# A change to a kernel

A Trainium2 kernel in Tile for eight cores. Each change is traced through the code before it is run; then its result is given, and at the end why.

## The inputs

From the reference program:

~~~python
kernel_name = 'mk_vit_tower_d1_tok_img1024_r4_cdf952'
~~~

The reference program's inputs, by name, type and shape, before any split over the cores:

~~~text
x: bfloat16 [16, 3, 256, 256]
L0_tok_scharr: bfloat16 [2, 1, 3, 3]
L0_attn_W_dq: bfloat16 [256, 64]
L0_attn_W_uq: bfloat16 [64, 256]
L0_attn_W_dkv: bfloat16 [256, 64]
L0_attn_W_uk: bfloat16 [64, 256]
L0_attn_W_uv: bfloat16 [64, 256]
L0_attn_W_o: bfloat16 [256, 256]
L0_ffn_weight: bfloat16 [256, 256]
~~~

## The kernel

This version passes the check below.

~~~python
import concourse.bass as bass
import concourse.tile as tile
from concourse import mybir
from concourse.libnrt import PhysicalAddress
from concourse.replica_groups import get_dma_mask_from_physical, logical_to_physical_core_id
F32 = mybir.dt.float32
F16 = mybir.dt.float16
BF16 = mybir.dt.bfloat16
ALU = mybir.AluOpType
ACT = mybir.ActivationFunctionType
AX = mybir.AxisListType.X
GRAY = (0.2989, 0.587, 0.114)
EPS = 1e-5
def input_shard_spec():
    return {"x": (("core_a", "core_b", "hbm"), None, None, None)}
def kernel(tc, ins, outs):
    nc = tc.nc
    x = ins["x"]
    out = outs[0]
    scharr = ins["L0_tok_scharr"]
    with (
        tc.sbuf_pool(name="const", bufs=1) as cp,
        tc.sbuf_pool(name="work", bufs=2) as wp,
        tc.sbuf_pool(name="pt", bufs=4) as ptp,
        tc.psum_pool(name="ps1", bufs=2) as ps1,
        tc.psum_pool(name="ps2", bufs=3) as ps2,
        tc.psum_pool(name="psm", bufs=1) as psm,
    ):
        with tc.manual_schedule():
            kb = cp.tile([128, 18], BF16, name="kb")
            nc.sync.dma_start(
                out=kb[:],
                in_=scharr[:, :, :, :].rearrange("e o y x -> (o e y x)").unsqueeze(0).broadcast_to([128, 18]),
            )
            X = cp.tile([128, 2, 2, 3, 256], BF16, name="X")
            Wd = cp.tile([128, 2, 2, 64], BF16, name="Wd")
            WU = cp.tile([128, 512], BF16, name="WU")
            Wo = cp.tile([128, 2, 256], BF16, name="Wo")
            Wf = cp.tile([128, 2, 256], BF16, name="Wf")
            def load_x(b):
                for r in range(2):
                    nc.sync.dma_start(
                        out=X[:, b, r],
                        in_=x[b, :, r * 128 : (r + 1) * 128, :].rearrange("c p w -> p c w"),
                    )
            load_x(0)
            nc.sync.dma_start(out=Wd[:, :, 0], in_=ins["L0_attn_W_dq"][:, :].rearrange("(t p) d -> p t d", p=128))
            nc.sync.dma_start(out=Wd[:, :, 1], in_=ins["L0_attn_W_dkv"][:, :].rearrange("(t p) d -> p t d", p=128))
            nc.sync.dma_start(out=WU[0:64, 0:256], in_=ins["L0_attn_W_uq"][:, :])
            nc.sync.dma_start(out=WU[64:128, 0:256], in_=ins["L0_attn_W_uk"][:, :])
            nc.sync.dma_start(out=WU[64:128, 256:512], in_=ins["L0_attn_W_uv"][:, :])
            load_x(1)
            nc.sync.dma_start(out=Wf[:], in_=ins["L0_ffn_weight"][:, :].rearrange("(t p) d -> p t d", p=128))
            nc.sync.dma_start(out=Wo[:], in_=ins["L0_attn_W_o"][:, :].rearrange("(t p) d -> p t d", p=128))
            pid = nc.sync.partition_id()
            warm = cp.tile([128, 1], F32, name="warm")
            nc.vector.memset(warm[:], 1.0)
            nc.scalar.activation(out=warm[:], in_=warm[:], func=ACT.Exp)
            zt = cp.tile([128, 512], BF16, name="zt")
            nc.gpsimd.memset(zt[:].bitcast(F32), 0.0)
            idf = cp.tile([128, 128], F32, name="idf")
            nc.gpsimd.memset(idf[:], 1.0)
            nc.gpsimd.affine_select(
                out=idf[:], in_=idf[:], pattern=[[1, 128]], compare_op=ALU.is_equal, fill=0.0,
                base=0, channel_multiplier=-1,
            )
            band = cp.tile([128, 3, 132], F16, name="band")
            nc.gpsimd.memset(band[:], 1.0)
            for dy in range(3):
                nc.gpsimd.affine_select(
                    out=band[:, dy], in_=band[:, dy], pattern=[[1, 132]], compare_op=ALU.is_equal,
                    fill=0.0, base=-3 + dy, channel_multiplier=-1,
                )
            G = cp.tile([128, 2, 2, 258], F16, name="G")
            nc.gpsimd.memset(G[:, :, :, 0:1], 0.0)
            nc.gpsimd.memset(G[:, :, :, 257:258], 0.0)
            T = cp.tile([128, 6, 386], F16, name="T")
            nc.vector.memset(T[:], 0.0)
            idb = cp.tile([128, 128], BF16, name="idb")
            idh = cp.tile([128, 128], F16, name="idh")
            nc.vector.tensor_copy(out=idb[:], in_=idf[:])
            nc.vector.tensor_copy(out=idh[:], in_=idf[:])
            pm = cp.tile([128, 2], F32, name="pm")
            cst = cp.tile([128, 2], F32, name="cst")
            for par in range(2):
                nc.vector.reduce_sum(
                    out=pm[:, par : par + 1], in_=idf[:].rearrange("p (j a c) -> p j a c", a=2, c=16)[:, :, par, :],
                    axis=mybir.AxisListType.XY,
                )
                nc.vector.reduce_sum(
                    out=cst[:, par : par + 1], in_=idf[:].rearrange("p (j c) -> p j c", c=32)[:, :, 16 - 16 * par], axis=AX
                )
            sel = cp.tile([128, 2, 128], F16, name="sel")
            ones = cp.tile([128, 256], F16, name="ones")
            crow = cp.tile([128, 2, 128], F16, name="crow")
            kbf = cp.tile([128, 2, 3, 3], F32, name="kbf")
            nc.vector.tensor_scalar(
                out=kbf[:].rearrange("p e y x -> p (e y x)"), in0=kb[:], scalar1=0.5, scalar2=None, op0=ALU.mult
            )
            P0 = cp.tile([128, 6, 132], F16, name="P0")
            P1 = cp.tile([128, 6, 132], F16, name="P1")
            P2 = cp.tile([128, 6, 132], F16, name="P2")
            def tap(dy, i, P, eng):
                k = kbf[:, i // 3, dy, i % 3 : i % 3 + 1]
                if eng is nc.scalar:
                    eng.activation(out=P[:, i], in_=band[:, dy], func=ACT.Copy, scale=k)
                else:
                    eng.tensor_scalar(out=P[:, i], in0=band[:, dy], scalar1=k, scalar2=None, op0=ALU.mult)
            def join_taps(e, last):
                i = slice(3 * e, 3 * e + 3)
                if last:
                    nc.vector.tensor_tensor(out=T[:, i, 128:260], in0=P0[:, i], in1=P1[:, i], op=ALU.add)
                else:
                    nc.vector.tensor_tensor(out=P1[:, i], in0=P1[:, i], in1=P2[:, i], op=ALU.add)
            t0 = [wp.tile([128, 2, 256], F32, name="t0") for b in range(2)]
            t1 = [wp.tile([128, 2, 256], F32, name="t1") for b in range(2)]
            def gray0(b, r):
                nc.scalar.mul(out=t0[b][:, r], in_=X[:, b, r, 0], mul=GRAY[0])
            def gray1(b, r):
                nc.vector.scalar_tensor_tensor(
                    out=t1[b][:, r], in0=X[:, b, r, 1], scalar=GRAY[1], in1=t0[b][:, r], op0=ALU.mult, op1=ALU.add
                )
            def gray2(b, r):
                nc.vector.scalar_tensor_tensor(
                    out=G[:, b, r, 1:257], in0=X[:, b, r, 2], scalar=GRAY[2], in1=t1[b][:, r], op0=ALU.mult,
                    op1=ALU.add,
                )
            def conv(b, gap=None):
                E = ps1.tile([128, 2, 512], F32, name="E", tag="s1")
                for e in range(2):
                    for r in range(2):
                        for dx in range(3):
                            nc.tensor.matmul(
                                E[:, r, e * 256 : e * 256 + 256], lhsT=T[:, e * 3 + dx, 130:258],
                                rhs=G[:, b, r, dx : dx + 256], start=(e == 0 and dx == 0), stop=False,
                                skip_group_check=True,
                            )
                if gap is not None:
                    gap()
                for e in range(2):
                    for dx in range(3):
                        last = e == 1 and dx == 2
                        nc.tensor.matmul(
                            E[:, 0, e * 256 : e * 256 + 256], lhsT=T[0:32, e * 3 + dx, 2:130],
                            rhs=G[0:32, b, 1, dx : dx + 256], start=False, stop=last, skip_group_check=True,
                        )
                        nc.tensor.matmul(
                            E[:, 1, e * 256 : e * 256 + 256], lhsT=T[96:128, e * 3 + dx, 258:386],
                            rhs=G[96:128, b, 0, dx : dx + 256], start=False, stop=last, skip_group_check=True,
                            tile_position=(96, 0),
                        )
                return E
            h = [cp.tile([128, 2, 256], F16, name=f"h{b}") for b in range(2)]
            hT = [None, None]
            QT, KT = [None] * 2, [None] * 2
            eps = cp.tile([128, 1], F32, name="eps")
            nc.vector.memset(eps[:], EPS)
            nhalf = cp.tile([128, 2], F32, name="nhalf")
            nc.vector.memset(nhalf[:], -0.5)
            def rstd(mv, tag):
                ve = wp.tile([128, 2], F32, name=f"ve{tag}")
                rs = wp.tile([128, 2], F32, name=f"rs{tag}")
                nc.vector.tensor_scalar(out=ve[:], in0=mv[:, :, 1], scalar1=EPS, scalar2=None, op0=ALU.add)
                nc.gpsimd.tensor_tensor(out=rs[:], in0=ve[:], in1=nhalf[:], op=ALU.pow)
                return rs
            def absolute(b, E, am, r):
                nc.scalar.activation(out=am[0][:, r], in_=E[:, r], func=ACT.Abs)
            def edge_tiles():
                return (
                    wp.tile([128, 2, 512], F16, name="a"), wp.tile([128, 2, 6], F32, name="st"),
                    wp.tile([128, 2, 2], F32, name="mv"),
                )
            def edge(b, am, r):
                nc.vector.tensor_tensor(out=h[b][:, r], in0=am[0][:, r, 0:256], in1=am[0][:, r, 256:512], op=ALU.add)
            def stat(src, am, r):
                nc.vector.bn_stats(out=am[1][:, r], in_=src[:, r])
            def aggr(am):
                for r in range(2):
                    nc.vector.bn_aggr(out=am[2][:, r], in_=am[1][:, r])
            def norm(b, am, rs):
                mv = am[2]
                hn = wp.tile([128, 2, 256], F16, name="hn")
                for r in range(2):
                    nc.vector.tensor_scalar(
                        out=hn[:, r], in0=h[b][:, r], scalar1=mv[:, r, 0:1], scalar2=rs[:, r : r + 1],
                        op0=ALU.subtract, op1=ALU.mult,
                    )
                return hn
            def transpose_h(b, hn):
                QT[b] = wp.tile([128, 2, 256], F16, name="QT")
                KT[b] = wp.tile([128, 2, 2, 256], F16, name="KT")
                hT[b] = wp.tile([128, 2, 2, 128], F16, name="hT")
                if b == 0:
                    tpt = []
                    for r in range(2):
                        tps = ps2.tile([128, 2, 128], F16, name="tps", tag="s2")
                        for t in range(2):
                            nc.tensor.transpose(tps[:, t], hn[:, r, t * 128 : (t + 1) * 128], idh[:])
                        tpt.append(tps)
                    nc.scalar.copy(out=hT[b][:, :, 0], in_=tpt[0][:])
                    nc.vector.tensor_copy(out=hT[b][:, :, 1], in_=tpt[1][:])
                else:
                    tps = ps2.tile([128, 2, 2, 128], F16, name="tps", tag="s2")
                    for r in range(2):
                        for t in range(2):
                            nc.tensor.transpose(tps[:, t, r], hn[:, r, t * 128 : (t + 1) * 128], idh[:])
                    nc.scalar.copy(out=hT[b][:], in_=tps[:])
            qkt = {}
            def project_q(b, gs, pool, tag):
                bank = pool.tile([128, 2, 256], F32, name=f"q{tag}", tag=tag)
                for g in gs:
                    qkt[b, g, 0] = bank
                    for t in range(2):
                        nc.tensor.matmul(
                            bank[:, g], lhsT=WQ[:, t, g * 128 : g * 128 + 128],
                            rhs=hT[b][:, t].rearrange("p r c -> p (r c)"), start=(t == 0), stop=(t == 1),
                        )
            def project_k(b, g, pool, tag, pars=(0, 1)):
                bank = pool.tile([128, 2, 256], F32, name=f"k{tag}", tag=tag)
                for i, par in enumerate(pars):
                    qkt[b, g, 1, par] = bank
                    o = bank[:, par]
                    nc.tensor.matmul(
                        o, lhsT=crow[:, par], rhs=ones[:], start=(i == 0), stop=False, skip_group_check=True
                    )
                    for t in range(2):
                        nc.tensor.matmul(
                            o, lhsT=WK[:, t, par, g * 128 : g * 128 + 128],
                            rhs=hT[b][:, t].rearrange("p r c -> p (r c)"), start=False, stop=(t == 1),
                            skip_group_check=True,
                        )
            def take_q(b, gs, eng=None):
                i = slice(gs[0], gs[-1] + 1)
                if eng is nc.vector:
                    eng.tensor_copy(out=QT[b][:, i], in_=qkt[b, gs[0], 0][:, i])
                else:
                    nc.scalar.copy(out=QT[b][:, i], in_=qkt[b, gs[0], 0][:, i])
            def take_k(b, g, pars=(0, 1), eng=None):
                i = slice(pars[0], pars[-1] + 1)
                if eng is nc.vector:
                    eng.tensor_copy(out=KT[b][:, g, i], in_=qkt[b, g, 1, pars[0]][:, i])
                else:
                    nc.scalar.copy(out=KT[b][:, g, i], in_=qkt[b, g, 1, pars[0]][:, i])
            def project_v(b):
                vps = ps2.tile([128, 2, 256], F32, name="vps", tag="s2")
                for r in range(2):
                    for t in range(2):
                        nc.tensor.matmul(
                            vps[:, r], lhsT=hT[b][:, t, r], rhs=WV[:, t], start=(t == 0), stop=(t == 1)
                        )
                qkt[b] = vps
            def take_v(b):
                nc.scalar.copy(out=VA[b][:, :, :, 0:16], in_=qkt[b][:].rearrange("p r (h d) -> p r h d", d=16))
            quad = lambda n: (n // 4, (n // 2) % 2, n % 2)
            s1t, s2t, mxt, r2t, ptt, ont = {}, {}, {}, {}, {}, {}
            Osb = [wp.tile([128, 2, 256], F16, name="Osb") for b in range(2)]
            def row_mm(o, lhsT, rhs, j, start, stop):
                nc.tensor.matmul(
                    o, lhsT=lhsT, rhs=rhs, start=start, stop=stop, skip_group_check=True, tile_position=(32 * j, 0)
                )
            diag = lambda ap: ap.rearrange("p (a c) -> p a c", c=128)[:, 0:3:2]
            def p1(n, half):
                b, g, par = quad(n)
                s1t[n, half] = ps1.tile([128, 2, 512], F32, name="s1", tag="s1")
                heads = [(2 * half + i, s1t[n, half][:, i, 0:384]) for i in range(2)]
                for j, o in heads:
                    rows = slice(32 * j, 32 * j + 32)
                    row_mm(diag(o), MQ[rows, 0], MK[rows], j, True, False)
                for j, o in heads:
                    rows = slice(32 * j, 32 * j + 32)
                    row_mm(o[:, 0:128], QT[b][rows, g, 0:128], KT[b][rows, g, par, 0:128], j, False, False)
                for j, o in heads:
                    rows = slice(32 * j, 32 * j + 32)
                    row_mm(o[:, 128:384], QT[b][rows, g, 128:256], KT[b][rows, g, par], j, False, True)
            def p2(n, half, wide=False):
                b, g, par = quad(n)
                if half == 0:
                    ptt[n] = ptp.tile([128, 4, 384], F16, name="PT")
                if wide:
                    s2w = ps1.tile([128, 2, 512], F32, name="s1", tag="s1")
                    heads = [(2 * half + i, s2w[:, i, 0:384]) for i in range(2)]
                else:
                    heads = [
                        (2 * half + i, ps2.tile([128, 512], F32, name="s2", tag="s2")[:, 0:384]) for i in range(2)
                    ]
                for j, o in heads:
                    rows = slice(32 * j, 32 * j + 32)
                    row_mm(diag(o), MK[rows, 0], MQ[rows], j, True, False)
                    row_mm(o[:, 0:256], KT[b][rows, g, par, 0:128], r2t[n][rows], j, False, False)
                    row_mm(o[:, 256:384], KT[b][rows, g, par, 128:256], r2t[n][rows, 128:256], j, False, True)
                s2t[n, half] = s2w[:, :, 0:384] if wide else heads
            def exps(n, half):
                if isinstance(s2t[n, half], list):
                    for j, o in s2t[n, half]:
                        nc.scalar.activation(out=ptt[n][:, j], in_=o, func=ACT.Exp, scale=64.0)
                else:
                    nc.scalar.activation(
                        out=ptt[n][:, 2 * half : 2 * half + 2], in_=s2t[n, half], func=ACT.Exp, scale=64.0
                    )
            def reduce(n, half):
                if half == 0:
                    mxt[n] = wp.tile([128, 4, 3], F32, name="mx")
                nc.vector.tensor_reduce(
                    out=mxt[n][:, 2 * half : 2 * half + 2],
                    in_=s1t[n, half][:, :, 0:384].rearrange("p s (a c) -> p s a c", c=128), axis=AX, op=ALU.max,
                    negate=True,
                )
            def negmax(n):
                c = 16 - 16 * (n % 2)
                nm = NM[n % 4]
                mx = mxt[n]
                nc.vector.tensor_copy(out=nm[:, 0, :, c], in_=mx[:, :, 0])
                nc.vector.tensor_tensor(out=nm[:, 1, :, c], in0=mx[:, :, 1], in1=mx[:, :, 2], op=ALU.min)
            def nt(n, mnt=None):
                b, g, par = quad(n)
                mnt = mb[:, 256:512] if mnt is None else mnt
                nc.tensor.matmul(
                    mnt, lhsT=sel[:, par], rhs=QT[b][:, g], start=True, stop=False, skip_group_check=True
                )
                for q in range(2):
                    nc.tensor.matmul(
                        mnt[:, q * 128 : q * 128 + 128], lhsT=NM[n % 4][:, q].rearrange("p a c -> p (a c)"),
                        rhs=idh[:], start=False, stop=True, skip_group_check=True,
                    )
                r2t[n] = wp.tile([128, 256], F16, name="R2")
                nc.scalar.copy(out=r2t[n][:], in_=mnt)
            def hold():
                for i in range(3):
                    nc.tensor.matmul(
                        mb[:, 0:120], lhsT=zt[:, 0:128], rhs=zt[:, 0:120], start=True, stop=True,
                        skip_group_check=True,
                    )
            mvt = {}
            def av(n, dummies=True, tile=None):
                b, g, par = quad(n)
                PT = ptt[n]
                mv = mb if tile is None else tile
                if len(mv.shape) == 3:
                    mvt[n] = mv[:, :, 384:452].rearrange("p q (j d) -> p q j d", j=4)
                else:
                    mvt[n] = mv[:, 0:136].rearrange("p (q j d) -> p q j d", q=2, j=4)
                if dummies:
                    hold()
                for j in range(4):
                    hg = g * 8 + 2 * j + par
                    nc.tensor.matmul(
                        mvt[n][:, 0, j], lhsT=PT[:, j, 0:128], rhs=VA[b][:, 0, hg], start=True, stop=True,
                        skip_group_check=True,
                    )
                    nc.tensor.matmul(
                        mvt[n][:, 1, j], lhsT=PT[:, j, 128:256], rhs=VA[b][:, 0, hg], start=True, stop=False,
                        skip_group_check=True,
                    )
                    nc.tensor.matmul(
                        mvt[n][:, 1, j], lhsT=PT[:, j, 256:384], rhs=VA[b][:, 1, hg], start=False,
                        stop=True, skip_group_check=True,
                    )
            rct = {}
            def recip(n):
                rct[n] = wp.tile([128, 2, 4], F32, name="rc")
                nc.vector.reciprocal(out=rct[n][:], in_=mvt[n][:, :, :, 16])
            def post(n):
                b, g, par = quad(n)
                if par == 0:
                    ont[n // 2] = wp.tile([128, 2, 4, 2, 16], F16, name="On")
                nc.vector.tensor_tensor(
                    out=ont[n // 2][:, :, :, par], in0=mvt[n][:, :, :, 0:16],
                    in1=rct[n][:].unsqueeze(3).broadcast_to([128, 2, 4, 16]), op=ALU.mult,
                )
            def otrans(u, eng=None, ops=None):
                b, g = u // 2, u % 2
                if ops is None:
                    ops = ps2.tile([128, 2, 128], F16, name="ops", tag="s2")[:]
                for q in range(2):
                    nc.tensor.transpose(ops[:, q], ont[u][:, q].rearrange("p j a c -> p (j a c)"), idh[:])
                copy = nc.scalar.copy if eng is None else eng.tensor_copy
                copy(out=Osb[b][:, g], in_=ops.rearrange("p a c -> p (a c)"))
            Ys = [None, None]
            ppt = {}
            def wo(b, g):
                if g == 0:
                    ppt[b] = ps2.tile([128, 2, 256], F32, name="pp", tag="s2")
                for q in range(2):
                    nc.tensor.matmul(
                        ppt[b][:, q], lhsT=Osb[b][:, g, q * 128 : q * 128 + 128], rhs=Woh[:, g],
                        start=(g == 0 and q == 0), stop=(g == 1), skip_group_check=True,
                    )
            bk = [{}, {}]
            def back_tiles(b):
                v = bk[b]
                v["h2"] = wp.tile([128, 2, 256], F16, name="h2")
                v["st"] = wp.tile([128, 2, 6], F32, name="stb")
                v["mv"] = wp.tile([128, 2, 2], F32, name="mvb")
                v["rs"] = wp.tile([128, 2], F32, name="rsb")
                v["nT"] = wp.tile([128, 2, 2, 128], F16, name="nT")
                Ys[b] = [wp.tile([128, 256], BF16, name=f"Y{q}") for q in range(2)]
            def back_psum(b):
                if b == 0:
                    bk[b]["tp"] = ps2.tile([128, 2, 2, 128], F16, name="tp0", tag="s2")
                else:
                    bk[b]["pp"] = [ps2.tile([128, 256], F32, name="pp1", tag="s2") for q in range(2)]
            def transpose_wo(tr):
                wt = tr[:, 0:256].bitcast(F16).rearrange("p (t c) -> p t c", t=2)
                for t in range(2):
                    for g in range(2):
                        nc.tensor.transpose(
                            wt[:, t, g * 128 : g * 128 + 128], Woh[:, g, t * 128 : t * 128 + 128], idh[:]
                        )
                return wt
            def compose_wo():
                ws = ps1.tile([128, 2, 512], F32, name="ws", tag="s1")[:, 0].rearrange("p (g c) -> p g c", g=2)
                for g in range(2):
                    for t in range(2):
                        nc.tensor.matmul(
                            ws[:, g], lhsT=WoT[:, t, g * 128 : g * 128 + 128], rhs=ST[:, t],
                            start=(g == 0 and t == 0), stop=(t == 1), skip_group_check=True,
                        )
                return ws
            def transpose_raw(tr):
                hp = tr[:, 256:512].bitcast(F16).rearrange("p (t r c) -> p t r c", t=2, r=2)
                for r in range(2):
                    for t in range(2):
                        nc.tensor.transpose(hp[:, t, r], h[1][:, r, t * 128 : (t + 1) * 128], idh[:])
                return hp
            def ffn_tile(b):
                bk[b]["fp"] = ps1.tile([128, 2, 512], F32, name="fp", tag="s1")[:, 0].rearrange("p (q c) -> p q c", q=2)
            def ffn_part(lhs, rhs, first, last):
                for q in range(2):
                    for t in range(2) if rhs is ST else (last,):
                        nc.tensor.matmul(
                            bk[1]["fp"][:, q], lhsT=lhs[:, t, q * 128 : q * 128 + 128], rhs=rhs[:, t],
                            start=(first and q == 0 and t == 0), stop=(last == 1), skip_group_check=True,
                        )
            def residual():
                for q in range(2):
                    nc.tensor.matmul(
                        bk[1]["pp"][q][:], lhsT=idh[:], rhs=h[1][:, q], start=True, stop=False, skip_group_check=True
                    )
            def wo1(g):
                for q in range(2):
                    nc.tensor.matmul(
                        bk[1]["pp"][q][:], lhsT=Osb[1][:, g, q * 128 : q * 128 + 128], rhs=Woh[:, g], start=False,
                        stop=(g == 1), skip_group_check=True,
                    )
            def back_h2(b, q):
                nc.vector.tensor_tensor(out=bk[b]["h2"][:, q], in0=ppt[b][:, q], in1=h[b][:, q], op=ALU.add)
            def back_t(b, q):
                for t in range(2):
                    nc.tensor.transpose(
                        bk[b]["tp"][:, q, t], bk[b]["h2"][:, q, t * 128 : (t + 1) * 128], idh[:]
                    )
            def back_nt(b, q, copy):
                copy(out=bk[b]["nT"][:, q], in_=bk[b]["tp"][:, q])
            def back_stats(b, q):
                v = bk[b]
                nc.vector.bn_stats(out=v["st"][:, q], in_=v["h2"][:, q])
            def back_rstd(b):
                v = bk[b]
                for q in range(2):
                    nc.vector.bn_aggr(out=v["mv"][:, q], in_=v["st"][:, q])
                ve = wp.tile([128, 2], F32, name="veb")
                nc.vector.tensor_scalar(out=ve[:], in0=v["mv"][:, :, 1], scalar1=EPS, scalar2=None, op0=ALU.add)
                nc.gpsimd.tensor_tensor(out=v["rs"][:], in0=ve[:], in1=nhalf[:], op=ALU.pow)
            def back_root(q):
                v = bk[1]
                nc.vector.bn_aggr(out=v["mv"][:, q], in_=v["st"][:, q])
                sd = wp.tile([128, 1], F32, name="sd")
                nc.scalar.activation(out=sd[:], in_=v["mv"][:, q, 1:2], func=ACT.Sqrt, bias=eps[:])
                return sd
            def back_ffn(b, q):
                for t in range(2):
                    nc.tensor.matmul(
                        bk[b]["fp"][:, q], lhsT=bk[b]["nT"][:, q, t], rhs=ST[:, t], start=(t == 0), stop=(t == 1)
                    )
            def back_y(b, q):
                v = bk[b]
                nc.vector.scalar_tensor_tensor(
                    out=Ys[b][q][:], in0=v["fp"][:, q], scalar=v["rs"][:, q : q + 1], in1=v["h2"][:, q], op0=ALU.mult,
                    op1=ALU.add,
                )
            wz = psm.tile([128, 512], F32, name="wz", tag="mb")
            def spin(n):
                for i in range(n):
                    nc.tensor.matmul(wz[:], lhsT=zt[:, 0:128], rhs=zt[:], start=True, stop=True)
            spin(12)
            for i in range(6):
                tap(1, i, P1, nc.vector)
            for i in range(4):
                tap(2, i, P2, nc.gpsimd)
            for i in range(2):
                tap(0, i, P0, nc.scalar)
            gray0(0, slice(0, 1))
            tap(0, 2, P0, nc.scalar)
            gray0(0, slice(1, 2))
            for i in range(4, 6):
                tap(2, i, P2, nc.scalar)
            for i in range(3, 6):
                tap(0, i, P0, nc.scalar)
            gray1(0, slice(0, 1))
            gray2(0, slice(0, 1))
            gray1(0, slice(1, 2))
            gray2(0, slice(1, 2))
            join_taps(0, False)
            join_taps(1, False)
            join_taps(0, True)
            join_taps(1, True)
            nc.vector.tensor_tensor(out=pm[:], in0=pm[:], in1=cst[:], op=ALU.add)
            for par in range(2):
                nc.vector.tensor_scalar(
                    out=sel[:, par], in0=idh[:], scalar1=pm[:, par : par + 1], scalar2=None, op0=ALU.mult
                )
            nc.gpsimd.memset(crow[:], 0.0)
            nc.gpsimd.memset(ones[:], 1.0)
            for par in range(2):
                nc.gpsimd.memset(
                    crow[0:1, par].rearrange("p (j c) -> p j c", c=32)[:, :, 16 - 16 * par : 17 - 16 * par], 1.0
                )
            WK = cp.tile([128, 2, 2, 256], F16, name="WK")
            nc.gpsimd.memset(WK[:].bitcast(F32), 0.0)
            mf = cp.tile([128, 2, 4, 32], BF16, name="mf")
            for side, (tail, fills) in enumerate(
                (
                    (0.0, (2.0**-49, 2.0**-16, 2.0**17, 2.0**50, 0.0)),
                    (-(2.0**70), (-(2.0**27), -(2.0**-6), -(2.0**-39), -(2.0**-72), 0.0)),
                )
            ):
                nc.gpsimd.memset(mf[:, side], tail)
                for n, fill in enumerate(fills):
                    nc.gpsimd.affine_select(
                        out=mf[:, side], in_=mf[:, side], pattern=[[0, 4], [-4, 32]], compare_op=ALU.is_ge, fill=fill,
                        base=-(4 - n), channel_multiplier=1,
                    )
            NM = [cp.tile([128, 2, 4, 32], F16, name=f"NM{i}") for i in range(4)]
            for i in range(4):
                nc.gpsimd.memset(NM[i][:].bitcast(F32), 0.0)
            VA = [cp.tile([128, 2, 16, 17], F16, name=f"VA{b}") for b in range(2)]
            for b in range(2):
                nc.gpsimd.memset(VA[b][:, :, :, 16:17], 1.0)
            tp = ps2.tile([128, 2, 128], BF16, name="tp", tag="s2")
            for t in range(2):
                nc.tensor.transpose(tp[:, t], Wd[:, t].rearrange("p a d -> p (a d)"), idb[:])
            WdT = cp.tile([128, 2, 128], BF16, name="WdT")
            nc.scalar.copy(out=WdT[:], in_=tp[:])
            WQ = cp.tile([128, 2, 256], F16, name="WQ")
            WV = cp.tile([128, 2, 256], F16, name="WV")
            E0 = conv(0)
            wq = ps2.tile([128, 2, 256], F32, name="wq", tag="s2")
            wk = [ps2.tile([128, 512], F32, name="wk", tag="s2") for t in range(2)]
            for t in range(2):
                nc.tensor.matmul(wk[t][:], lhsT=WdT[64:128, t], rhs=WU[64:128], start=True, stop=True)
            for t in range(2):
                nc.tensor.matmul(wq[:, t], lhsT=WdT[0:64, t], rhs=WU[0:64, 0:256], start=True, stop=True)
            gray0(1, slice(0, 1))
            gray0(1, slice(1, 2))
            sg0 = cp.tile([128, 2, 256], F16, name="sg0")
            sg = cp.tile([128, 2, 256], F16, name="sg")
            sgs = cp.tile([128, 2], F32, name="sgs")
            for r in range(2):
                gray1(1, slice(r, r + 1))
                gray2(1, slice(r, r + 1))
            nc.vector.tensor_scalar(out=sg0[:], in0=Wf[:], scalar1=0.0, scalar2=None, op0=ALU.is_lt)
            mps = ps2.tile([128, 2, 128], BF16, name="mps", tag="s2")
            def transpose_mask():
                for side in range(2):
                    nc.tensor.transpose(mps[:, side], mf[:, side].rearrange("p a c -> p (a c)"), idb[:])
            E1 = conv(1, transpose_mask)
            MQ = cp.tile([128, 2, 128], BF16, name="MQ")
            MK = cp.tile([128, 2, 128], BF16, name="MK")
            ST = cp.tile([128, 2, 256], F16, name="ST")
            def sign(ob):
                nc.vector.scalar_tensor_tensor(
                    out=sg[:, ob], in0=Wf[:, ob], scalar=0.0, in1=sg0[:, ob], op0=ALU.is_gt, op1=ALU.subtract,
                    accum_out=sgs[:, ob : ob + 1],
                )
            def center_sign():
                nc.gpsimd.tensor_scalar(out=sgs[:], in0=sgs[:], scalar1=1.0 / 256.0, scalar2=None, op0=ALU.mult)
                for ob in range(2):
                    nc.gpsimd.tensor_scalar(
                        out=sg[:, ob], in0=sg[:, ob], scalar1=sgs[:, ob : ob + 1], scalar2=None, op0=ALU.subtract
                    )
            def transpose_sign():
                sps = ps2.tile([128, 2, 2, 128], F16, name="sps", tag="s2")
                for ib in range(2):
                    for ob in range(2):
                        nc.tensor.transpose(sps[:, ib, ob], sg[:, ob, ib * 128 : (ib + 1) * 128], idh[:])
                nc.scalar.copy(out=ST[:], in_=sps[:].rearrange("p a b c -> p a (b c)"))
            am0, am1 = edge_tiles(), edge_tiles()
            for r in range(2):
                absolute(0, E0, am0, r)
            sign(0)
            heads = lambda ap: ap.rearrange("p (n a c) -> p n a c", a=2, c=16)
            for par in range(2):
                for t in range(2):
                    nc.scalar.copy(
                        out=heads(WK[:, t, par])[:, :, par], in_=heads(wk[t][:, 0:256])[:, :, par]
                    )
            for t in range(2):
                nc.scalar.copy(out=WV[:, t], in_=wk[t][:, 256:512])
            nc.scalar.mul(out=WQ[:], in_=wq[:], mul=0.25 / 64)
            edge(0, am0, 0)
            stat(h[0], am0, 0)
            edge(0, am0, 1)
            stat(h[0], am0, 1)
            aggr(am0)
            rs0 = rstd(am0[2], "a")
            nc.vector.tensor_copy(out=MQ[:], in_=mps[:, 0:1].broadcast_to([128, 2, 128]))
            nc.vector.tensor_copy(out=MK[:], in_=mps[:, 1:2].broadcast_to([128, 2, 128]))
            sign(1)
            hn0 = norm(0, am0, rs0)
            absolute(1, E1, am1, 0)
            spin(2)
            edge(1, am1, 0)
            transpose_h(0, hn0)
            absolute(1, E1, am1, 1)
            project_k(0, 0, ps2, "s2", (0,))
            project_q(0, (0,), ps2, "s2")
            project_k(0, 0, psm, "mb", (1,))
            stat(h[1], am1, 0)
            take_k(0, 0, (0,))
            take_q(0, (0,), nc.vector)
            edge(1, am1, 1)
            take_k(0, 0, (1,))
            stat(h[1], am1, 1)
            aggr(am1)
            Woh = cp.tile([128, 2, 256], F16, name="Woh")
            nc.gpsimd.tensor_copy(out=Woh[:], in_=Wo[:])
            WoT = cp.tile([128, 2, 256], F16, name="WoT")
            WoS = cp.tile([128, 2, 256], F16, name="WoS")
            hR = cp.tile([128, 2, 2, 128], F16, name="hR")
            every = [[cp.tile([128, 8, 256], BF16, name=f"every{b}{q}") for q in range(2)] for b in range(2)]
            pieces = [(0, 0), (0, 1), (1, 0), (1, 1)]
            def gather():
                with tc.collective(
                    replica_groups=[list(range(8))], shared_outs=[every[b][q][:] for b, q in pieces], sems=4
                ) as cc:
                    for arm in tc.SwitchCoreId([mybir.EngineType.Pool], n=128):
                        rank = arm.logical % 8
                        base = arm.logical - rank
                        dst = PhysicalAddress.from_phys(logical_to_physical_core_id(base), node_id=arm.pa.node_id)
                        if rank != 0:
                            mask = get_dma_mask_from_physical(int(arm) % 128, logical_to_physical_core_id(base))
                            for sem, (b, q) in zip(cc.sems, pieces):
                                cc.remote_dma(
                                    every[b][q][:, rank], Ys[b][q][:], remote_sem=sem, pid=dst.pnc,
                                    routing_id=dst.rid, dma_engine_mask=mask,
                                )
                        else:
                            inc = 0
                            for o in range(1, 8):
                                m = get_dma_mask_from_physical(logical_to_physical_core_id(base + o), int(arm) % 128)
                                inc += bin(m).count("1")
                            cc.wait_entry_barrier(synchronizes=[every[b][q][:] for b, q in pieces])
                            for sem, (b, q) in zip(cc.sems, pieces):
                                cc.wait_inc(sem, inc, acquire=[every[b][q][:]])
            ov = out[:, :, :].rearrange("(c b) (r p) w -> b r p c w", b=2, p=128)
            def store():
                with tc.If(pid == 0):
                    for b in range(2):
                        for q in range(2):
                            nc.sync.dma_start(out=ov[b, q, :, 0], in_=Ys[b][q][:])
                        for q in range(2):
                            nc.sync.dma_start(out=ov[b, q, :, 1:8], in_=every[b][q][:, 1:8])
            p1(0, 0)
            p1(0, 1)
            for n in range(8):
                if n == 1:
                    mb = psm.tile([128, 512], F32, name="mb")
                if n >= 1:
                    nt(n - 1)
                reduce(n, 0)
                if n >= 2:
                    p2(n - 2, 1)
                    exps(n - 2, 1)
                if n < 7:
                    p1(n + 1, 0)
                else:
                    tr = ps1.tile([128, 2, 512], F32, name="tr", tag="s1")[:, 0]
                    wt = transpose_wo(tr)
                    hp = transpose_raw(tr)
                reduce(n, 1)
                negmax(n)
                if n >= 4:
                    recip(n - 4)
                    post(n - 4)
                if n == 0:
                    project_k(0, 1, ps2, "s2")
                    project_q(0, (1,), ps2, "s2")
                    project_v(0)
                    take_k(0, 1)
                    take_q(0, (1,))
                    take_v(0)
                    rs1 = rstd(am1[2], "a")
                    center_sign()
                if n < 7:
                    p1(n + 1, 1)
                if 3 <= n < 7:
                    av(n - 3, False, s1t[n + 1, 1])
                if n >= 1:
                    hold()
                if n == 1:
                    hn1 = norm(1, am1, rs1)
                    transpose_h(1, hn1)
                if n == 2:
                    project_k(1, 0, ps2, "s2")
                    take_k(1, 0)
                    project_q(1, (0, 1), ps2, "s2")
                    take_q(1, (0, 1))
                if n == 3:
                    transpose_sign()
                if n == 4:
                    project_k(1, 1, ps2, "s2")
                    take_k(1, 1)
                if n == 6:
                    otrans(0)
                if n == 7:
                    otrans(1)
                    project_v(1)
                    take_v(1)
                if n >= 1:
                    p2(n - 1, 0)
                    exps(n - 1, 0)
            back_tiles(0)
            back_tiles(1)
            nt(7, ps1.tile([128, 2, 512], F32, name="s1", tag="s1")[:, 0, 0:256])
            av(4, False, mb)
            recip(4)
            post(4)
            nc.vector.tensor_copy(out=hR[:], in_=hp)
            nc.vector.tensor_copy(out=WoT[:], in_=wt)
            wo(0, 0)
            wo(0, 1)
            p2(6, 1)
            exps(6, 1)
            for half in range(2):
                p2(7, half, True)
                exps(7, half)
            nc.scalar.activation(out=warm[:], in_=warm[:], func=ACT.Sqrt)
            for q in range(2):
                back_h2(0, q)
            back_psum(0)
            for q in range(2):
                back_t(0, q)
            for q in range(2):
                back_stats(0, q)
            back_rstd(0)
            for q in range(2):
                back_nt(0, q, nc.vector.tensor_copy)
            av(5, False, mb)
            av(6, False, mb[:, 136:272])
            rc56 = wp.tile([128, 2, 2, 4], F32, name="rc56")
            nc.vector.reciprocal(
                out=rc56[:], in_=mb[:, 0:272].rearrange("p (n q j d) -> p n q j d", n=2, q=2, j=4)[:, :, :, :, 16]
            )
            for n in (5, 6):
                rct[n] = rc56[:, n - 5]
                post(n)
            ops2 = ps2.tile([128, 2, 128], F16, name="ops", tag="s2")[:]
            bk[0]["fp"] = ps2.tile([128, 2, 256], F32, name="fp0", tag="s2")
            for q in range(2):
                back_ffn(0, q)
            back_y(0, 0)
            av(7, False, ps1.tile([128, 2, 512], F32, name="av7", tag="s1")[:, 0])
            recip(7)
            post(7)
            otrans(2, nc.vector, ops2)
            ws = compose_wo()
            otrans(3, nc.vector, mb[:, 384:512].bitcast(F16).rearrange("p (q c) -> p q c", q=2))
            nc.scalar.copy(out=WoS[:], in_=ws)
            back_y(0, 1)
            back_psum(1)
            residual()
            wo1(0)
            wo1(1)
            ffn_tile(1)
            ffn_part(hR[:].rearrange("p t r c -> p t (r c)"), ST, True, 0)
            ffn_part(Osb[1], WoS, False, 0)
            ffn_part(Osb[1], WoS, False, 1)
            v = bk[1]
            sd = [None, None]
            nc.scalar.copy(out=v["h2"][:, 1], in_=v["pp"][1][:])
            nc.vector.bn_stats(out=v["st"][:, 0], in_=v["pp"][0][:])
            nc.scalar.copy(out=v["h2"][:, 0], in_=v["pp"][0][:])
            sd[0] = back_root(0)
            nc.vector.bn_stats(out=v["st"][:, 1], in_=v["pp"][1][:])
            sd[1] = back_root(1)
            for q in range(2):
                nc.vector.reciprocal(out=v["rs"][:, q : q + 1], in_=sd[q][:])
                back_y(1, q)
            gather()
            store()
~~~

## The check

Each version is built for the chip and then run in the instruction-level simulator with its race detector on. The run must end, and the outputs must be finite and agree with the reference within bounds. A version can fail by a data race, a semaphore race, a deadlock, NaN or inf, wrong values, a read of memory that it has not written, or a refusal by the build. The simulator fills memory that was never written with NaN and refuses most reads of bytes that still belong to an earlier tile. Tile gives a tile its slot at its first write; tiles of one tag take their slots in the order in which the code first writes them, while other ready work may be reordered; a deadlock over slots is found when the kernel is built.

## Change 1, to the kernel above

~~~diff
--- before.py
+++ after.py
@@ -662,21 +662,16 @@
                             nc.sync.dma_start(out=ov[b, q, :, 1:8], in_=every[b][q][:, 1:8])
             p1(0, 0)
             p1(0, 1)
+            reduce(0, 0)
+            p1(1, 0)
             for n in range(8):
                 if n == 1:
                     mb = psm.tile([128, 512], F32, name="mb")
                 if n >= 1:
                     nt(n - 1)
-                reduce(n, 0)
                 if n >= 2:
                     p2(n - 2, 1)
                     exps(n - 2, 1)
-                if n < 7:
-                    p1(n + 1, 0)
-                else:
-                    tr = ps1.tile([128, 2, 512], F32, name="tr", tag="s1")[:, 0]
-                    wt = transpose_wo(tr)
-                    hp = transpose_raw(tr)
                 reduce(n, 1)
                 negmax(n)
                 if n >= 4:
@@ -697,6 +692,14 @@
                     av(n - 3, False, s1t[n + 1, 1])
                 if n >= 1:
                     hold()
+                if n < 7:
+                    reduce(n + 1, 0)
+                if n < 6:
+                    p1(n + 2, 0)
+                elif n == 6:
+                    tr = ps1.tile([128, 2, 512], F32, name="tr", tag="s1")[:, 0]
+                    wt = transpose_wo(tr)
+                    hp = transpose_raw(tr)
                 if n == 1:
                     hn1 = norm(1, am1, rs1)
                     transpose_h(1, hn1)
~~~

### Trace

1. The diff, hunk by hunk.
 - Before the loop: `reduce(0, 0)` and `p1(1, 0)` are added (`mxt[0]`, and an "s1" tile of two PSUM banks).
 - Loop head: `reduce(n, 0)` is removed, as are `p1(n + 1, 0)` and the `n == 7` block of `tr`, `wt`, `hp`.
 - After `hold()`: `reduce(n + 1, 0)` for n < 7, `p1(n + 2, 0)` for n < 6, and the `tr` block at n == 6. They stand ahead of `if n == 1`, `if n == 2`, `if n == 3`, `if n == 4`.

2. Does the order of first writes for tag "s1" change? Before: (0,0), (0,1), (1,0), (1,1), (2,0) and so on up to (7,1), `tr`. After: (0,0), (0,1), (1,0) before the loop; trip 0 writes (1,1), (2,0); trip 1 writes (2,1), (3,0); trip 5 writes (6,1), (7,0); trip 6 writes (7,1), `tr`. The sequence is the same, with half 0 on one slot and half 1 on the other. The count of tiles does not change.

3. Can a slot wait close a cycle? `p1(2, 0)` in trip 0 takes the slot of (1,0), whose last reader is `reduce(1, 0)`, written just before it. `p1(1, 1)` takes the slot of (0,1), read by `reduce(0, 1)` earlier in trip 0. In trip 6 `p1(7, 1)` takes the slot of (6,1). That tile also held `mvt[2]`, read by `recip(2)` and `post(2)` earlier in trip 6. `tr` takes the slot of (7,0) after `reduce(7, 0)`. Every release stands earlier in program order, so no cycle appears here.

4. Is `mxt` still correct? `reduce(n + 1, 0)` makes `mxt[n + 1]` after `negmax(n)` has read `mxt[n]`. `reduce(n + 1, 1)` fills entries 2:4 in the next trip, before `negmax(n + 1)`. "mx" has two buffers. This closes.

5. Are the operands of the early `tr` ready in trip 6? `Woh` is written by `nc.gpsimd.tensor_copy(out=Woh[:], in_=Wo[:])` before the loop, and `h[1]` by both `edge(1, ...)` calls there. `hp` and `wt` are read only after the loop. This closes.

6. What does each moved `p1` read, and who wrote it? `quad(n)` gives b = n // 4, g = (n // 2) % 2. `p1(1, 0)` before the loop reads b = 0, g = 0, par = 1: `take_k(0, 0, (1,))` and `take_q(0, (0,), nc.vector)` have been written. In trip 0, `p1(2, 0)` reads b = 0, g = 1: `take_k(0, 1)` and `take_q(0, (1,))` stand in the same trip's `if n == 0`, above the new line. In trip 1, `p1(3, 0)` reads the same g. These close.

7. Trip 2: `p1(4, 0)` has quad (1, 0, 0). It executes `row_mm(o[:, 0:128], QT[b][rows, g, 0:128], KT[b][rows, g, par, 0:128], ...)` with b = 1, g = 0. `QT[1]` and `KT[1]` exist as tile objects, since `transpose_h(1, hn1)` in trip 1 called `wp.tile` for them; so Python finds no None. Does anything write them by then? `transpose_h` writes only `hT[1]`. Their first writers are `take_k(1, 0)` and `take_q(1, (0, 1))` under `if n == 2`, which now stands below `p1(n + 2, 0)`. Previously this `p1(4, 0)` ran in trip 3, after both.

8. Could scheduling bring the writes forward? The kernel runs under `tc.manual_schedule()`, and dependencies follow the access history in program order. The later writes are therefore write-after-read against these matmuls, not their producers. The projections feeding the takes, `project_k(1, 0, ...)` and `project_q(1, (0, 1), ...)`, also follow on the TensorE queue, where the Trainium skill's PSUM page says MATMULs start and complete in program order. Hence the reads meet tiles with no write at all. A read dependency on a later write would be needed for a deadlock, and no printed line makes one.

9. The remaining trips: `p1(5, 0)` in trip 3 has b = 1, g = 0, written in trip 2. `p1(6, 0)` in trip 4 reads `KT[1][:, 1]`, whose writer `take_k(1, 1)` stands under `if n == 4`, again below. That is a second read of the same kind. `p1(7, 0)` in trip 5 is in order.

10. Slots, `mxt` and the `tr` block hold. The fault met first, on every schedule, is `p1(4, 0)` in trip 2 reading `QT[1]` and `KT[1]` before their first write; `p1(6, 0)` repeats it for `KT[1]`. NaN in the scores would follow only if that read were let through. The forecast is a refused read of unwritten memory.

Verdict before the run: it reads memory that it has not written, or goes out of bounds (chance of passing: 2 in 100).

### Result

The version read memory that it had not written, or went out of bounds.

~~~text
concourse.bass_interp.WorkerFailure: Worker process crashed during simulation: 1 (exit code 1), 2 (exit code 1), 3 (exit code 1), 4 (exit code 1), 5 (exit code 1), 6 (exit code 1), 7 (exit code 1), 8 (exit code 1)
Worker 1 raised RuntimeError: Attempt to read data for sbuf tensor QT_527 (id: 83) accessed memory that's uninitialized
(The other workers' errors are in this exception's `raised`, and on stderr.)
~~~

## Trying a fix

Steps 7 and 9 found this fault. The `QT_527` (id: 83) of worker 1 is `QT[1]`, read uninitialized by `p1(4, 0)`; all eight workers stopped. The moved `p1` must follow the takes of trips 2 and 4; the early `reduce` may stay.

~~~diff
--- before.py
+++ after.py
@@ -695,10 +695,4 @@
                 if n < 7:
                     reduce(n + 1, 0)
-                if n < 6:
-                    p1(n + 2, 0)
-                elif n == 6:
-                    tr = ps1.tile([128, 2, 512], F32, name="tr", tag="s1")[:, 0]
-                    wt = transpose_wo(tr)
-                    hp = transpose_raw(tr)
                 if n == 1:
                     hn1 = norm(1, am1, rs1)
@@ -714,4 +708,10 @@
                     project_k(1, 1, ps2, "s2")
                     take_k(1, 1)
+                if n < 6:
+                    p1(n + 2, 0)
+                elif n == 6:
+                    tr = ps1.tile([128, 2, 512], F32, name="tr", tag="s1")[:, 0]
+                    wt = transpose_wo(tr)
+                    hp = transpose_raw(tr)
                 if n == 6:
                     otrans(0)
~~~

`p1(4, 0)` now follows `take_k(1, 0)` and `take_q(1, (0, 1))`, and `p1(6, 0)` follows `take_k(1, 1)`. The "s1" order stays (n + 1, 1), then (n + 2, 0), with `reduce(n + 1, 0)` releasing the slot first. The projections use "s2", whose order is unchanged, so no slot cycle appears. The remaining risk is a hidden fault around the early `tr`, whose readers stand after the loop; its operands are complete by trip 6. Chance of passing: 91 in 100.

The patched version passed the check.

The run confirms that no unwritten read remains in the simulator; the patched version was not run on a chip. The patch cures the fault, and the early `reduce` and the `p1` before the loop stay. It orders more than needed: in trips 1 and 3 `p1` now stands behind `transpose_h(1, hn1)` and `transpose_sign()` without needing them. By the same reading, lifting only the `if n == 2` and `if n == 4` blocks above `p1` would also serve; that version was not run.

## Why change 1 failed

The deciding rule follows from the check's refusal of a read of memory that has not been written: in this kernel, the bytes that a matmul reads must be written, in program order, before it. Before change 1, `p1(4, 0)` ran in trip 3 and `p1(6, 0)` in trip 5, each one trip after the last of the takes that it needs.

A chip would take leftover bytes into `mxt[4]`. That maximum is a shift that `p2` and the division can cancel, but arbitrary bytes can overflow or empty the exponentials.

The trace in hindsight. Steps 7 and 9 hold and decide the case. Step 7 has one inexact phrase, "`transpose_h` writes only `hT[1]`": for b = 1 it also writes the PSUM tile `tps`. It writes neither `QT[1]` nor `KT[1]`, so the finding stands.

Step 8 rests on an assumption about `tc.manual_schedule()`, whose body is not printed; the result agrees with no writer being brought forward. The NaN alternative in step 10 is settled: the read was refused.

The second fault, `KT[1]` group 1 in `p1(6, 0)`, was never reached by a message. The patched version lacks it, because `p1(6, 0)` now follows `take_k(1, 1)` in trip 4. A deadlock over slots is found when the kernel is built, and the failing version reached the simulator, so its build already agrees with steps 2 and 3. The pass of the patched version also agrees with steps 4 and 5 on `mxt` and the early `tr`, which the failing run did not carry through to checked outputs.

To carry over. When a software-pipelined stage is issued earlier, take the trips where the batch or group index changes and check that a write of the very bytes that it reads still precedes the moved read in program order. Creating a tile is not writing it, and a write to one group of a tile, as `take_k(1, 0)` makes to `KT[1]`, does not cover another group.
